# A change to a kernel

A Trainium2 kernel in Tile. Each change is traced through the code before it is run; then its result is given, and at the end why.

## The kernel

This version passes the check below. Parts that the changes do not touch are left out, as marked.

~~~python
import math
from contextlib import ExitStack
import concourse.bass as bass
import concourse.tile as tile
from concourse import mybir
from concourse._compat import with_exitstack
from concourse.bass import ds
from concourse.masks import make_identity
F32 = mybir.dt.float32
I32 = mybir.dt.int32
AF = mybir.ActivationFunctionType
ALU = mybir.AluOpType
AX = mybir.AxisListType
PSUM = bass.MemoryType.PSUM
DRAM = bass.MemoryType.DRAM
P = 128
CH = 56
JB = 7
NJ = 4
S, V = 64, 32
F = S + 3 * V
EPS = 1e-5
NEG = -1.0e30
GR = 8
WN = 64
WC = 3
WM = 32
HW = 42
# ... lines 29 to 34 stand in the diff
    ap = ap.unsqueeze(axis)
# ... lines 36 to 39 left out
def kernel_body(ctx: ExitStack, tc: tile.TileContext, t: dict, out: bass.AP):
    nc = tc.nc
# ... lines 42 to 48 stand in the diff
    NROWS = NP + P
    NCH = NIT * CH
    NG = NCH // GR
    NW = 2 * NG
# ... lines 53 to 58 stand in the diff
    make_identity(nc, ident)
    before = const.tile([P, P], F32, name="before")
# ... lines 61 to 73 left out
    vec.tensor_copy(trash, trash_i)
# ... lines 75 to 83 stand in the diff
        return w
    def load_scaled(pool_, src, rows, cols, name, scale):
        w = load(pool_, src, rows, cols, name)
# ... lines 87 to 95 left out
    def load_top(pool_, src, rows, cols, name):
        w = pool_.tile([P, cols], F32, name=name)
        vec.memset(w, 0.0)
        nc.sync.dma_start(w[0:rows, :], src)
        return w
# ... lines 101 to 104 left out
    late = dram.tile([NIT * P, CH], F32, name="late")
    sh_l1 = dram.tile([NIT * P, CH * 4], F32, name="sh_l1")
    late0 = dram.tile([NCH, P], F32, name="late0")
# ... lines 108 to 113 stand in the diff
    tab_w = {0: [(4, HW)], 1: [(1, 192)], 2: [(4, 161)], 3: [(4, 160)]}
    tabs = {
        l: [[dram.tile([n, NROWS, w], F32, name=f"tab{l}_{k}_{n}") for n, w in tab_w[l]] for k in range(tab_n[l])]
        for l in range(4)
    }
    with tc.tile_pool(name="prep", bufs=1) as prep:
# ... lines 120 to 153 left out
        with tc.tile_pool(name="prep_ps", bufs=2, space=PSUM) as ps, tc.tile_pool(name="prep_sb", bufs=3) as sb:
            for c in range(0, NCH, P):
                m = min(P, NCH - c)
                pt = ps.tile([P, P], F32, name="pt")
# ... lines 158 to 174 left out
    with tc.tile_pool(name="win", bufs=1) as sb, tc.tile_pool(name="winp", bufs=1, space=PSUM) as ps:
# ... lines 176 to 218 left out
        def highest(b0, n, K):
# ... lines 220 to 223 left out
            while step < n:
                vec.tensor_copy(hi[1 - i][:, 0:step], hi[i][:, 0:step])
                vec.tensor_tensor(hi[1 - i][:, step:], hi[i][:, step:], hi[i][:, 0 : n - step], ALU.max)
                step, i = step * 2, 1 - i
# ... lines 228 to 233 left out
        def spread(x, n):
            pw = ps.tile([P, 2, 1024], F32, name="pw")
            for i in range(2):
                for lo in range(0, n, 512):
# ... lines 238 to 250 stand in the diff
        b0 = bad[:, 0, 0:NW0]
        vec.tensor_copy(d, di.rearrange("p a c -> p (a c)"))
        vec.tensor_copy(b0, d[0:1, 0:NCH:WC])
# ... lines 254 to 263 left out
        nb = sb.tile([P, NCH], F32, name="nb")
        for q in range(WC):
            m = -(-(NCH - q) // WC)
            dq = d[:, q:NCH:WC]
            bq, sq = nb[:, 0:m], r[:, 0:m]
            vec.tensor_sub(bq, dq, pw[:, 0, 0:m])
            vec.tensor_scalar(sq, bq, 0.0, None, ALU.is_lt)
# ... lines 271 to 277 stand in the diff
        b0 = bad[:, 0, :]
# ... lines 279 to 300 left out
        nb = sb.tile([P, NCH], F32, name="nb")
# ... lines 302 to 311 left out
        nb = sb.tile([P, NCH], F32, name="nb")
# ... lines 313 to 319 left out
        for c in range(0, NCH, P):
            m = min(P, NCH - c)
            pt = ps.tile([P, P], F32, name="pt")
            pe.transpose(pt[0:m, :], d[:, c : c + m], ident)
# ... lines 324 to 333 stand in the diff
            st = sb.tile([P, NJ, 6], F32, name=name + "_st", bufs=2)
            self.mv = sb.tile([P, NJ, 2], F32, name=name + "_mv", bufs=2)
            self.rs = sb.tile([P, NJ], F32, name=name + "_rs", bufs=2)
            for j in range(m):
                vec.bn_stats(st[:, j, :], y[:, j, :])
                vec.bn_aggr(self.mv[:, j, :], st[:, j, :])
        def root(self):
            act.activation(self.rs[:, 0 : self.m], self.rs[:, 0 : self.m], AF.Sqrt)
        def scale(self, y, o):
            vec.reciprocal(self.rs[:, 0 : self.m], self.rs[:, 0 : self.m])
            for j in range(self.m):
# ... lines 345 to 355 stand in the diff
        first, last = 2, 6
# ... lines 357 to 362 stand in the diff
            pass
        def turn(self, i):
            pass
# ... lines 366 to 372 stand in the diff
                vec.tensor_scalar(norm.rs[:, 0:m], norm.mv[:, 0:m, 1], EPS, None, ALU.add)
# ... lines 374 to 377 left out
        def y(self, b):
            if ("y", b) not in self.at:
                self.at["y", b] = self.sb.tile([P, NJ, F], F32, name="y", bufs=3)
            return self.at["y", b]
    class Sums(Post):
        def __init__(self, sb, ps, w, l):
            super().__init__(sb, ps, w)
# ... lines 385 to 411 stand in the diff
                o = xs[:, at : at + n * m].rearrange("p (i w) -> p i w", i=n)
                ts = [self.at["tb", b, k, 0][:, i, j * w : j * w + m] for k in range(2)]
                vec.tensor_add(o, ts[0], ts[1])
        def turn(self, i):
            if self.l == 1:
                return
            xs, w = self.at.pop(("xs", i)), self.w
            n = len(w)
            if self.l == 2:
                c = self.at["c", i] = self.sb.tile([P, 2], F32, name="c", bufs=4)
                vec.tensor_scalar(c[:, 0:1], xs[:, 448:449], 1.0, None, ALU.max)
# ... lines 423 to 432 stand in the diff
                    pe.transpose(pt[0:m, k, :], xs[:, lo : lo + m], ident)
                act.copy(xt[:, k0 : k0 + full, :], pt[:, 0:full, :])
                if full < len(part):
# ... lines 436 to 446 stand in the diff
                pe.matmul(po[:, at : at + c], xt[0:m, k, :], m_w, start=first, stop=last)
                n = max(n, at + c)
            sk = self.at["sk", b][:, j, :]
            if l == 2:
                c = self.at.pop(("c", i))
                vec.tensor_scalar(c[:, 0:1], po[:, F : F + 1], c[:, 1:2], None, ALU.mult)
                vec.scalar_tensor_tensor(self.y(b)[:, j, :], po[:, 0:F], c[:, 0:1], sk, ALU.mult, ALU.add)
# ... lines 454 to 460 stand in the diff
                    vec.tensor_add(y, y, x)
            else:
                o = self.at["sk", b][:, 0:m, :]
# ... lines 464 to 475 left out
            super().end(b, k)
# ... lines 477 to 491 stand in the diff
                mx = sb.tile([P, 4, NJ], F32, name="mx", bufs=2)[:, :, 0:m]
# ... lines 493 to 509 left out
            if q == min(3, m - 1):
                av = self.at["av", b] = sb.tile([P, NJ, F], F32, name="av", bufs=3)
                s_ = av[:, 0:m, 0:S].rearrange("p j (h a) -> p h j a", h=4)
                v_ = av[:, 0:m, S:F].rearrange("p j (h a) -> p h j a", h=4)
# ... lines 514 to 532 stand in the diff
                v_rs, mean = v_.rs[:, 0:m], v_.mv[:, 0:m, 0]
                vec.tensor_mul(v_rs, mean, mean)
                vec.tensor_add(v_rs, v_rs, v_.mv[:, 0:m, 1])
                vec.tensor_scalar(v_rs, v_rs, 3.0, EPS, ALU.mult, ALU.add)
                s_.root()
# ... lines 538 to 544 stand in the diff
                xn = self.y(b)[:, 0:m, :]
                s_.scale(x[:, :, 0:S], xn[:, :, 0:S])
                vec.tensor_mul(xn[:, :, 0:S], xn[:, :, 0:S], bc(w["gamma_s"], 1, m))
                vec.tensor_add(xn[:, :, 0:S], xn[:, :, 0:S], bc(w["beta_s"], 1, m))
                vec.reciprocal(v_.rs[:, 0:m], v_.rs[:, 0:m])
                vec.tensor_mul(xn[:, :, S:F], x[:, :, S:F], bc(v_.rs[:, 0:m], 2, 3 * V))
                vec.tensor_mul(xn[:, :, S:F], xn[:, :, S:F], bc(w["gamma_v3"], 1, m))
# ... lines 552 to 581 stand in the diff
                self.at["f", b] = (
                    self.sb.tile([P, NJ, F], F32, name="f", bufs=2),
# ... lines 584 to 590 stand in the diff
            if ss == 96:
                k_, p_ = (x.rearrange("p (a c) -> p a c", a=2) for x in (k[:, j, :], po))
                pairs.append((k_, p_[:, :, 0:96]))
            else:
                pairs += [(k[:, j, 0:ss], po[:, 0:ss]), (k[:, j, ss:], po[:, ss + F : ss + 256])]
            for o, p_ in pairs:
                if l == 1:
                    act.copy(o, p_)
# ... lines 599 to 625 stand in the diff
                    post.turn(i - T)
                if 0 <= i - D < J:
                    pre.turn(i - D)
                if 0 <= i - T - 1 < J:
# ... lines 630 to 641 stand in the diff
        def wv(lo):
# ... lines 643 to 668 left out
        at = 0
# ... lines 670 to 683 left out
    class Pair23:
# ... lines 685 to 688 left out
        def __init__(self, l, w, sb, ps, ns, gi, rel, y, e_at, rows, prs, os):
            self.l, self.w, self.sb, self.ps, self.ns = l, w, sb, ps, ns
            self.gi, self.rel, self.y, self.e_at, self.rows, self.prs, self.os = gi, rel, y, e_at, rows, prs, os
            self.n = sum(ns)
            self.mate, self.paired = None, False
            self.halves = [h for h in range(2) if ns[h]]
# ... lines 695 to 712 left out
        def load(self):
            self.f = self.sb.tile([P, 2 * WC, F], F32, name="f", bufs=3)
            for c in range(self.n):
# ... lines 716 to 722 stand in the diff
                    pe.matmul(ph[:, q], w["w1"][0:k, :], self.e[0:k, q], start=True, stop=True)
            self.hid = self.sb.tile([P, WC * P], F32, name="hid", bufs=2)
            act.activation(self.hid[:, 0:m], ph[:, 0:m], AF.Silu, scale=w["hs"])
        def weights(self):
            w, w_z = self.w["w2"], self.w["w2z"]
            wn = w.shape[-1]
# ... lines 729 to 744 left out
                on = self.sb.tile([P, 2 * WC, WM], F32, name="on", bufs=2)
# ... lines 746 to 771 left out
# ... lines 772 to 778 stand in the diff
# ... lines 779 to 791 left out
        def write(self, h):
            tab = tabs[self.l][h][0]
# ... lines 794 to 800 stand in the diff
            ts = [sb.tile([P, 2 * WC, nb * V + (l == 2)], F32, name=f"pr{i}") for i in range(k)]
# ... lines 802 to 806 left out
        def rows_of(sb, k):
            ts = [sb.tile([P, 161 if l == 2 else 160], F32, name=f"o{i}") for i in range(k)]
            if l == 2:
                for x in ts:
# ... lines 811 to 823 stand in the diff
                        q = slice(c0, c0 + sum(ns))
                        def e_at(c, n, c0=c0):
                            return t[ft][:, (c0 + c) * P : (c0 + c + n) * P]
                        rows = win0B[:, 2 * s : 2 * s + 2]
# ... lines 828 to 833 left out
                    load = x1.load() if x1 else iter(())
# ... lines 835 to 851 left out
                    if x6 and 1 in x6.halves:
# ... lines 853 to 861 stand in the diff
            nc.sync.dma_start(far, late0e[rows, :])
# ... lines 863 to 866 left out
            at = io.tile([P, 1], F32, name="at")
# ... lines 868 to 879 left out
            for c0 in range(0, CH, 2 * WC):
# ... lines 881 to 892 left out
                for h in x.halves:
# ... lines 894 to 899 stand in the diff
            self.xts, self.zs, self.lvs = {}, {}, {}
            self.dst, self.rel, self.sh, self.e_at, self.src, self.srow, self.sc = dst, rel, sh, e_at, src, srow, sc
            self.tables = tables
        def load(self):
            sb, H = self.sb, GR // 2
            self.r = sb.tile([P, GR, P], I32, name="nodes", bufs=2)
            srow = self.srow.rearrange("o (c j) -> o c j", j=P)
            for c in range(0, GR, 2):
                yield nc.sync.dma_start(self.r[:, c : c + 2, :], srow[:, c : c + 2, :].to_broadcast([P, 2, P]))
            self.xw = sb.tile([P, F], F32, name="xw", bufs=3)
            if self.rel is None:
                _, base = nc.values_load_multi_w_load_instructions(
                    self.sc[0], engines=(mybir.EngineType.SP,), min_val=0, max_val=NP
                )
                self.dn = sb.tile([P, H * P], I32, name="dn", bufs=2)
                for h in range(2):
                    q = slice(h * WN, (h + 1) * WN)
                    nc.sync.dma_start(self.xw[q, :], feat[2][ds(base[h], WN), :])
                    yield nc.sync.dma_start(self.dn[q, :], self.dst(h).to_broadcast([WN, H * P]))
            else:
                gather(self.xw, feat[2][:, :], self.sc[0])
            self.e = sb.tile([P, H * P], F32, name="e", bufs=2)
            for h in range(2):
                yield nc.sync.dma_start(self.e[h * S : (h + 1) * S, :], self.e_at(h))
        def masks(self):
            sb, H = self.sb, GR // 2
            self.same = sb.tile([P, GR, P], F32, name="same", bufs=5)
# ... lines 927 to 931 left out
                on = sb.tile([P, H, 2, WN], F32, name="on", bufs=1)
# ... lines 933 to 936 left out
                pt = self.ps.tile([P, 512], F32, name="ph", bufs=1)
# ... lines 938 to 951 left out
            ph = self.ps.tile([P, 512], F32, name="ph", bufs=1)
# ... lines 953 to 959 left out
            pf = [self.ps.tile([P, 512], F32, name="pf", bufs=2)[:, 0 : F + 224] for h in range(2)]
# ... lines 961 to 972 left out
            pt = self.ps.tile([P, 3, P], F32, name="pt", bufs=2)
            for k in range(3):
                pe.transpose(pt[:, k, :], self.tp[:, c, k * P : (k + 1) * P], ident)
            self.xts[c] = self.sb.tile([P, 3, P], F32, name="xt", bufs=3)
# ... lines 977 to 994 left out
            po = self.ps.tile([P, 2, 256], F32, name="po", bufs=1)
# ... lines 996 to 1009 left out
    def edge_loop1(w, res):
        H = GR // 2
        tables = [x[0][0] for x in tabs[1]]
        with tc.tile_pool(name="sb1", bufs=2) as sb, tc.tile_pool(name="ps1", bufs=2, space=PSUM) as ps:
# ... lines 1014 to 1085 left out
            at = io.tile([P, 1], F32, name="at")
# ... lines 1087 to 1119 left out
        def __init__(self, w, sb, ps, n, k, radial, dst, gi, y, yc, ids, node_idx, rows, tps):
            self.w, self.sb, self.ps, self.n, self.np = w, sb, ps, n, n // 2
            self.k, self.radial, self.dst = k, radial, dst
            self.gi, self.y, self.yc, self.ids, self.node_idx = gi, y, yc, ids, node_idx
            self.rows, self.tps = rows, tps
            self.first, self.radial_next = True, None
            self.t, self.z, self.pa = {}, {}, {}
            self.f = self.xt = self.th = self.q = self.val = self.a = self.pz = self.po = None
            self.groups = [(g, c) for g, c in enumerate(ORDER0) if c < n]
# ... lines 1129 to 1132 left out
        def nodes(self):
            self.fw = self.sb.tile([P, F], F32, name="fw", bufs=4)
            gather(self.fw, feat[1][:, :], self.node_idx)
        def masks(self):
            self.on = self.sb.tile([P, 2, P], F32, name="on", bufs=3)
# ... lines 1138 to 1141 left out
            self.off = self.sb.tile([P, 2, P], F32, name="off", bufs=4)
# ... lines 1143 to 1185 left out
        def turned(self, c):
            if self.xt is None:
                self.xt = self.sb.tile([P, 3, WC0, P], F32, name="xt", bufs=2)
            act.copy(self.xt[:, :, c, :], self.t[c][:, 0 : 3 * P].rearrange("p (k e) -> p k e", k=3))
# ... lines 1190 to 1270 left out
                self.keep = sb.tile([P, 1], F32, name="keep", bufs=1)
# ... lines 1272 to 1282 left out
            self.py = self.sb.tile([P, WC0, 4, S], F32, name="py", bufs=2)
# ... lines 1284 to 1348 left out
        def __init__(self, sb, yb, parts, m):
            self.sb, self.yb, self.parts, self.m = sb, yb, parts, m
            self.yr = None
        def load(self, k):
            m = self.m
            if k not in self.parts:
                return
            if self.yr is None:
                self.y = next(self.yb)
                self.yr = self.sb.tile([P, self.y.shape[1], P], F32, name="yr", bufs=3)
            e, y = self.parts[k]
            for h in range(2):
                nc.scalar.dma_start(self.yr[32 * k + 16 * h : 32 * k + 16 * h + 16, 0:m, :], e)
            nc.scalar.dma_start(self.y[32 * k : 32 * k + 16, 0:m, :], y.to_broadcast([16, m, P]))
# ... lines 1363 to 1367 left out
        def __init__(self, sb, dst, m):
            self.sb, self.dst, self.m = sb, dst, m
        def load(self):
            n = self.dst[0].shape[1]
            self.dn = self.sb.tile([P, self.m, P], self.dst[0].dtype, name="dn", bufs=2)
            for g in range(4):
                nc.sync.dma_start(self.dn[32 * g : 32 * g + 32, 0:n, :], self.dst[g % 2].to_broadcast([32, n, P]))
# ... lines 1375 to 1388 left out
    def edge_loop0(w, res):
        with tc.tile_pool(name="sb0", bufs=1) as sb, tc.tile_pool(name="ps0", bufs=1, space=PSUM) as ps:
# ... lines 1391 to 1402 left out
            R = 4
# ... lines 1404 to 1421 left out
            NST = NCH // WC0
# ... lines 1423 to 1521 left out
        with tc.tile_pool(name="r_ps", bufs=1, space=PSUM) as ps:
# ... lines 1523 to 1528 left out
        with tc.tile_pool(name="r_sb", bufs=1) as sb:
# ... lines 1530 to 1538 left out
    res = resident(ctx.enter_context(tc.tile_pool(name="resident", bufs=1)))
    with ExitStack() as c0:
        wp = c0.enter_context(tc.tile_pool(name="w0", bufs=1))
        with tc.tile_pool(name="nodes0", bufs=2) as sb, tc.tile_pool(name="nodes0p", bufs=2, space=PSUM) as ps:
# ... lines 1543 to 1568 left out
            for k in range(3):
                q = slice(k * V, (k + 1) * V)
                nc.sync.dma_start(m3[96:P, k, 96:P], wv[S:96, :])
# ... lines 1572 to 1582 stand in the diff
            vec.memset(al, 0.0)
# ... lines 1584 to 1660 left out
        w1, w2 = {1: ("W_fc1", "W_fc2"), 2: ("Wfc1", "Wfc2"), 3: ("fc_w1", "fc_w2")}[l]
        nin, wn = (16, 192) if l == 2 else (64, 224)
        a = wp.tile([2 * nin, P], F32, name="w1")
        vec.memset(a, 0.0)
        b = wp.tile([P, wn], F32, name="w2")
# ... lines 1666 to 1699 left out
    def out_weights(wp, l):
# ... lines 1701 to 1705 left out
        rows = 448 if l == 2 else 640
# ... lines 1707 to 1709 left out
        def put(row, src, lo, scale=None):
            m, c = src.shape
            while m:
                k, p = row // P, row % P
                q = min(m, P - p)
                at = big[p : p + q, k, lo : lo + c]
                nc.sync.dma_start(at, src[0:q, :])
                if scale is not None:
                    vec.tensor_scalar(at, at, scale, None, ALU.mult)
                src, row, m = src[q:, :], row + q, m - q
# ... lines 1720 to 1734 left out
        else:
# ... lines 1736 to 1741 left out
                    vectors(at, 96, P, 3 - i - j, -1.0 if (j - i) % 3 == 1 else 1.0)
# ... lines 1743 to 1749 stand in the diff
            2: ("L2_gnn_Wl1_0", "L2_gnn_Wl1_1", "L2_gnn_Wsc0", "L2_gnn_Wsc1", s8, s32),
# ... lines 1751 to 1761 stand in the diff
                q = slice((i + 1) * V, (i + 2) * V)
                nc.sync.dma_start(v_[q, h * 3 * V + i * V : h * 3 * V + (i + 1) * V], t[x])
        if l != 1:
# ... lines 1765 to 1795 stand in the diff
    "L0_gnn_Wg", "L0_gnn_w2_ss", "L0_gnn_w2_sv", "L0_gnn_w2_vs", "L0_gnn_w2_vv0", "L0_gnn_w2_vv1",
    "L0_gnn_Ws_vlin", "L0_gnn_Wv_vlin", "L0_gnn_Wps", "L0_gnn_Wpv", "L1_gnn_W_skip0", "L1_gnn_W_skip1",
# ... lines 1798 to 1811 left out
    def padded(a, rows, value=0):
# ... lines 1813 to 1843 left out
    res = np.empty((n, F), got.dtype)
    res[:, order] = got[:n]
    return res
~~~

## The check

Each version is built for the chip and then run in the instruction-level simulator with its race detector on. The run must end, and the outputs must be finite and agree with the reference within bounds. A version can fail by a data race, a semaphore race, a deadlock, NaN or inf, wrong values, a read of memory that it has not written, or a refusal by the build. The simulator fills memory that was never written with NaN and refuses most reads of bytes that still belong to an earlier tile. Tile gives a tile its slot at its first write; tiles of one tag take their slots in the order in which the code first writes them, while other ready work may be reordered; a deadlock over slots is found when the kernel is built.

## Change 1, to the kernel above

~~~diff
--- before.py
+++ after.py
@@ -29,6 +29,7 @@
 WC0 = 4
 WM0 = 16
 ORDER0 = (0, 1, 2, 3)
+LAG = 6
 FAR = 1.0e6
 R2, R3 = 1.0 / math.sqrt(2.0), 1.0 / math.sqrt(3.0)
 def bc(ap, axis, n):
@@ -42,7 +43,23 @@
     vec, act, pe, pool = nc.vector, nc.scalar, nc.tensor, nc.gpsimd
     NP = t["x"].shape[0]
     J = NP // P
-    blocks = [(j, min(NJ, J - j)) for j in range(0, J, NJ)]
+    sizes = [NJ] * ((J - 6) // NJ)
+    while sum(sizes) < J:
+        left = J - sum(sizes)
+        sizes.append(2 if left > 4 else 1)
+    class Grid:
+        def __init__(self, n):
+            self.n = n
+            self.blocks = [(sum(n[:b]), m) for b, m in enumerate(n)]
+            self.place = [(b, j) for b, m in enumerate(n) for j in range(m)]
+        def parts(self, b):
+            j0, m = self.blocks[b]
+            return [(j - j0, k, slice(j * P, (j + k) * P)) for j, k in fine.blocks if j0 <= j < j0 + m]
+    fine = Grid(sizes)
+    coarse = Grid([min(NJ, J - j) for j in range(0, J, NJ)])
+    blocks = fine.blocks
+    def by_part(d):
+        return d.rearrange("(p j) w -> p j w", p=P)
     E = t["src_row"].shape[1]
     NIT = E // (P * CH)
     TRASH = NP
@@ -53,6 +70,10 @@
     NBLK = -(-(NP + WN) // WN)
     NW0 = -(-NCH // WC)
     NBLK0 = NP // WM
+    def late_at(b):
+        j0, m = blocks[b]
+        c = NCH if b == len(blocks) - 1 else min(NCH, -(-(j0 + m) * P * NCH // NP) + 2 * WC)
+        return (c - 1) // (2 * WC) + LAG
     const = ctx.enter_context(tc.tile_pool(name="const", bufs=1))
     dram = ctx.enter_context(tc.tile_pool(name="dram", bufs=1, space=DRAM))
     ident = const.tile([P, P], F32, name="ident")
@@ -75,9 +96,21 @@
     ones = const.tile([P, 1], F32, name="ones")
     vec.memset(ones, 1.0)
     X = const.tile([P, J, F], F32, name="X")
-    nc.sync.dma_start(X, t["x"].rearrange("(p j) f -> p j f", p=P))
     A = const.tile([P, J], F32, name="A")
-    nc.sync.dma_start(A, t["node_vec1"].rearrange("(p j) o -> p (j o)", p=P))
+    n_full = sizes.count(NJ)
+    q = n_full * NJ
+    nc.sync.dma_start(
+        X[:, 0:q, :].rearrange("p (b j) f -> p b (j f)", j=NJ),
+        t["x"][0 : q * P, :].rearrange("(b p j) f -> p b (j f)", p=P, j=NJ),
+    )
+    nc.sync.dma_start(
+        A[:, 0:q].rearrange("p (b j) -> p b j", j=NJ),
+        t["node_vec1"][0 : q * P, :].rearrange("(b p j) o -> p b (j o)", p=P, j=NJ),
+    )
+    for b in range(n_full, len(blocks)):
+        j0, m = blocks[b]
+        nc.sync.dma_start(X[:, j0 : j0 + m, :], by_part(t["x"][j0 * P : (j0 + m) * P, :]))
+        nc.sync.dma_start(A[:, j0 : j0 + m], t["node_vec1"][j0 * P : (j0 + m) * P, :].rearrange("(p j) o -> p (j o)", p=P))
     def load(pool_, src, rows, cols, name):
         w = pool_.tile([rows, cols], F32, name=name)
         nc.sync.dma_start(w, src)
@@ -108,6 +141,7 @@
     late0e = dram.tile([NIT * P, CH], F32, name="late0e")
     y_rows = dram.tile([NCH, P], F32, name="y_rows")
     feat = [dram.tile([NROWS if i in (1, 2) else NP, F], F32, name=f"feat{i}") for i in range(5)]
+    x_old = dram.tile([P, J, F], F32, name="x_old")
     skip_w = {1: 192, 2: 160, 3: 192}
     skip = {l: dram.tile([NP, w], F32, name=f"skip{l}") for l, w in skip_w.items()}
     tab_n = {0: 3, 1: 3, 2: 2, 3: 2}
@@ -238,13 +272,15 @@
                     hi = min(n, lo + 512)
                     pe.matmul(pw[:, i, lo:hi], one, x[:, i, lo:hi], start=True, stop=True)
             return pw
-        def outside():
+        def outside(early=None):
             vec.tensor_scalar(r, d, float(NP - 1), None, ALU.is_lt)
             vec.tensor_mul(a, a, r)
             vec.tensor_scalar(d, d, FAR, None, ALU.add)
             vec.tensor_mul(d, d, a)
             vec.tensor_scalar(d, d, -FAR, None, ALU.add)
             vec.tensor_reduce(s, a, AX.X, ALU.max)
+            if early is not None:
+                vec.tensor_tensor(s, s, early, ALU.max)
             pe.matmul(pn, s, ones, start=True, stop=True)
             vec.tensor_scalar(n, pn, 1.0, float(NIT), ALU.min, ALU.mult)
         bad = sb.tile([1, 2, NCH], F32, name="bad")
@@ -271,7 +307,16 @@
             vec.tensor_scalar(bq, bq, float(WM), None, ALU.is_ge)
             vec.tensor_add(bq, bq, sq)
             vec.tensor_tensor(a[:, q:NCH:WC], bq, bd[:, 0:m], ALU.max)
-        outside()
+        early = sb.tile([P, 1], F32, name="early")
+        for b, (j0, m) in enumerate(blocks):
+            c = min(NCH, (late_at(b) - LAG + 1) * 2 * WC)
+            nxt = min(NCH, (late_at(b + 1) - LAG + 1) * 2 * WC) if b + 1 < len(blocks) else NCH
+            if c < nxt:
+                pool.memset(nb[:, c:nxt], float((j0 + m) * P))
+        pool.memset(nb[:, 0 : min(NCH, (late_at(0) - LAG + 1) * 2 * WC)], 0.0)
+        vec.tensor_tensor(r, d, nb, ALU.is_lt)
+        vec.tensor_reduce(early, r, AX.X, ALU.max)
+        outside(early)
         vec.tensor_copy(todo0, n)
         nc.sync.dma_start(late0e.rearrange("(a p) c -> p a c", p=P), d.rearrange("p (a c) -> p a c", a=NIT))
         bad = sb.tile([1, 2, NCH], F32, name="bad")
@@ -324,10 +369,6 @@
             dt = sb.tile([P, P], F32, name="dt")
             vec.tensor_copy(dt[0:m, :], pt[0:m, :])
             nc.sync.dma_start(late0[c : c + m, :], dt[0:m, :])
-    def node_rows(d):
-        return d.rearrange("(p j) w -> p j w", p=P)
-    def flat_rows(d):
-        return d.rearrange("(p j) w -> p (j w)", p=P)
     class Norm:
         def __init__(self, sb, y, m, name="ln"):
             self.m = m
@@ -345,11 +386,20 @@
                 vec.tensor_scalar(
                     o[:, j, :], y[:, j, :], self.mv[:, j, 0:1], self.rs[:, j : j + 1], ALU.subtract, ALU.mult
                 )
+    class Banks:
+        def __init__(self, ps, shared=0):
+            self.ps, self.shared, self.grid = ps, shared, fine if shared else coarse
+        def get(self, name, bufs):
+            if self.shared:
+                name, bufs = "nodes", self.shared
+            return self.ps.tile([P, 512], F32, name=name, bufs=bufs)
+        def tiles(self, name, bufs, n):
+            return self.get(name, bufs)[:, 0 : n * P].rearrange("p (k e) -> p k e", e=P)
     def turned(sb, ps, x, name):
-        pt = ps.tile([P, 2, P], F32, name=name, bufs=1)
+        pt = ps.tiles(name, 1, 2)
         pe.transpose(pt[:, 0, :], x[:, 0:P], ident)
         pe.transpose(pt[:, 1, :], x[:, F - P : F], ident)
-        xt = sb.tile([P, 2, P], F32, name=name + "_t", bufs=3)
+        xt = sb.tile([P, 2, P], F32, name=name + "_t", bufs=2 if ps.shared else 3)
         act.copy(xt, pt)
         return xt
     class Post:
@@ -357,6 +407,7 @@
         def __init__(self, sb, ps, w):
             self.sb, self.ps, self.w = sb, ps, w
             self.at = {}
+            self.lean, self.grid = ps.shared > 0, ps.grid
         def load(self, b):
             pass
         def begin(self, i):
@@ -366,7 +417,7 @@
         def out(self, i):
             pass
         def end(self, b, k):
-            j0, m = blocks[b]
+            j0, m = self.grid.blocks[b]
             y = self.y(b)[:, 0:m, :]
             if k == 2:
                 norm = self.at["n", b] = Norm(self.sb, y, m)
@@ -385,27 +436,29 @@
             self.l = l
             self.cols = {1: 192, 2: 449, 3: 640}[l]
         def load(self, b):
-            l, (j0, m) = self.l, blocks[b]
+            l, (j0, m) = self.l, self.grid.blocks[b]
             for k in range(tab_n[l]):
                 for q, x in enumerate(tabs[l][k]):
                     n, w = x.shape[0], x.shape[2]
-                    o = self.sb.tile([P, n, NJ * w], F32, name=f"tb{q}", bufs={1: 9, 2: 6, 3: 6}[l])
-                    rows = x[:, 0:NP, :].rearrange("i (p j) w -> p i (j w)", p=P)
-                    nc.sync.dma_start(o[:, :, 0 : m * w], rows[:, :, j0 * w : (j0 + m) * w])
+                    o = self.sb.tile([P, n, NJ * w], F32, name=f"tb{q}", bufs=2 if self.lean else {1: 9, 2: 6, 3: 6}[l])
+                    for at, k_, q_ in self.grid.parts(b):
+                        rows = x[:, q_, :].rearrange("i (p j) w -> p i (j w)", p=P)
+                        nc.sync.dma_start(o[:, :, at * w : (at + k_) * w], rows)
                     self.at["tb", b, k, q] = o
             w = skip_w[l]
-            sk = self.sb.tile([P, NJ, w], F32, name="sk", bufs=4)
-            nc.sync.dma_start(sk[:, 0:m, :], node_rows(skip[l])[:, j0 : j0 + m, :])
+            sk = self.sb.tile([P, NJ, w], F32, name="sk", bufs=3 if self.lean else 4)
+            for at, k_, q_ in self.grid.parts(b):
+                nc.sync.dma_start(sk[:, at : at + k_, :], by_part(skip[l][q_, :]))
             self.at["sk", b] = sk
         def begin(self, i):
-            l, b, j = self.l, i // NJ, i % NJ
+            l, (b, j) = self.l, self.grid.place[i]
             if l == 1:
-                m = blocks[b][1]
+                m = self.grid.blocks[b][1]
                 o = self.at["sk", b][:, 0:m, :].rearrange("p j w -> p (j w)")
                 for k in range(min(j, 3), 3 if j == m - 1 else min(j + 1, 3)):
                     vec.tensor_add(o, o, self.at["tb", b, k, 0][:, 0, 0 : m * 192])
                 return
-            xs = self.at["xs", i] = self.sb.tile([P, self.cols], F32, name="xs", bufs=4)
+            xs = self.at["xs", i] = self.sb.tile([P, self.cols], F32, name="xs", bufs=2 if self.lean else 4)
             w = tabs[l][0][0].shape[2]
             for at, i, m in {2: [(288, slice(0, 1), 161), (0, slice(1, 4), 96)], 3: [(0, slice(0, 4), 160)]}[l]:
                 n = i.stop - i.start
@@ -423,10 +476,10 @@
                 vec.reciprocal(c[:, 0:1], c[:, 0:1])
                 vec.tensor_mul(c[:, 0:1], c[:, 0:1], A[:, i : i + 1])
                 vec.tensor_mul(c[:, 1:2], c[:, 0:1], c[:, 0:1])
-            xt = self.at["xt", i] = self.sb.tile([P, n, P], F32, name="xt", bufs=3)
+            xt = self.at["xt", i] = self.sb.tile([P, n, P], F32, name="xt", bufs=2 if self.lean else 3)
             for k0 in range(0, n, 4):
                 part = w[k0 : k0 + 4]
-                pt = self.ps.tile([P, 4, P], F32, name="pt", bufs=3)
+                pt = self.ps.tiles("pt", 3, 4)
                 full = sum(m == P or lo + P <= self.cols for lo, m, *_ in part)
                 for k, (lo, m, *_) in enumerate(part):
                     m = P if k < full else m
@@ -436,11 +489,11 @@
                     m = part[-1][1]
                     act.copy(xt[0:m, k0 + full, :], pt[0:m, full, :])
         def out(self, i):
-            l, b, j = self.l, i // NJ, i % NJ
+            l, (b, j) = self.l, self.grid.place[i]
             if l == 1:
                 return
             xt = self.at.pop(("xt", i))
-            po = self.ps.tile([P, 512], F32, name="po", bufs=2)
+            po = self.ps.get("po", 2)
             n = 0
             for k, (lo, m, m_w, at, first, last) in enumerate(self.w):
                 c = m_w.shape[-1]
@@ -454,7 +507,7 @@
             else:
                 vec.scalar_tensor_tensor(sk, po[:, 0:n], A[:, i : i + 1], sk, ALU.mult, ALU.add)
         def end(self, b, k):
-            j0, m = blocks[b]
+            j0, m = self.grid.blocks[b]
             x, y = X[:, j0 : j0 + m, :], self.y(b)[:, 0:m, :]
             if self.l == 2:
                 if k == 1:
@@ -477,15 +530,16 @@
     class Heads(Post):
         first = 5
         def load(self, b):
-            j0, m = blocks[b]
+            j0, m = self.grid.blocks[b]
             for k in range(tab_n[0]):
                 o = self.sb.tile([P, 4, NJ, HW], F32, name="tb", bufs=3 * tab_n[0])
-                rows = tabs[0][k][0][:, 0:NP, :].rearrange("i (p j) w -> p i j w", p=P)
-                nc.sync.dma_start(o[:, :, 0:m, :], rows[:, :, j0 : j0 + m, :])
+                for at, k_, q_ in self.grid.parts(b):
+                    rows = tabs[0][k][0][:, q_, :].rearrange("i (p j) w -> p i j w", p=P)
+                    nc.sync.dma_start(o[:, :, at : at + k_, :], rows)
                 self.at["tb", b, k] = o
         def begin(self, i):
-            sb, b, q = self.sb, i // NJ, i % NJ
-            j0, m = blocks[b]
+            sb, (b, q) = self.sb, self.grid.place[i]
+            j0, m = self.grid.blocks[b]
             ts = [self.at["tb", b, k][:, :, 0:m, :] for k in range(tab_n[0])]
             t0 = ts[0]
             if q == 0:
@@ -514,19 +568,21 @@
                 vec.tensor_mul(s_, t0[:, :, :, 0:16], bc(t0[:, :, :, 40], 3, 16))
                 vec.tensor_mul(v_, t0[:, :, :, 16:40], bc(t0[:, :, :, 40], 3, 24))
         def turn(self, i):
-            self.at["xt", i] = turned(self.sb, self.ps, self.at["av", i // NJ][:, i % NJ, :], "pt")
+            b, j = self.grid.place[i]
+            self.at["xt", i] = turned(self.sb, self.ps, self.at["av", b][:, j, :], "pt")
         def out(self, i):
             xt = self.at.pop(("xt", i))
-            po = self.ps.tile([P, 512], F32, name="po", bufs=2)
+            b, j = self.grid.place[i]
+            po = self.ps.get("po", 2)
             pe.matmul(po[:, 0:S], xt[:, 0, :], self.w["ps"], start=True, stop=True)
             pe.matmul(po[:, S:F], xt[:, 1, :], self.w["pv"], start=True, stop=True)
-            vec.scalar_tensor_tensor(self.y(i // NJ)[:, i % NJ, :], X[:, i, :], 2.0, po[:, 0:F], ALU.mult, ALU.add)
+            vec.scalar_tensor_tensor(self.y(b)[:, j, :], X[:, i, :], 2.0, po[:, 0:F], ALU.mult, ALU.add)
     class Norm0(Post):
         first, last = 0, 5
         def begin(self, i):
-            b, q = i // NJ, i % NJ
+            b, q = self.grid.place[i]
             if q == 0:
-                j0, m = blocks[b]
+                j0, m = self.grid.blocks[b]
                 x = X[:, j0 : j0 + m, :]
                 s_, v_ = Norm(self.sb, x[:, :, 0:S], m), Norm(self.sb, x[:, :, S:F], m, "lv")
                 vec.tensor_scalar(s_.rs[:, 0:m], s_.mv[:, 0:m, 1], EPS, None, ALU.add)
@@ -538,7 +594,7 @@
                 v_.root()
                 self.at["n", b] = s_, v_
         def end(self, b, k):
-            w, (j0, m) = self.w, blocks[b]
+            w, (j0, m) = self.w, self.grid.blocks[b]
             if k == 0:
                 s_, v_ = self.at.pop(("n", b))
                 x = X[:, j0 : j0 + m, :]
@@ -552,30 +608,34 @@
     class Pre0:
         def __init__(self, sb, ps, w, post):
             self.sb, self.ps, self.w, self.post, self.at = sb, ps, w, post, {}
+            self.grid = ps.grid
         def turn(self, i):
-            self.at["xt", i] = turned(self.sb, self.ps, self.post.y(i // NJ)[:, i % NJ, :], "pq")
+            b, j = self.grid.place[i]
+            self.at["xt", i] = turned(self.sb, self.ps, self.post.y(b)[:, j, :], "pq")
         def out(self, i):
-            w, b, j = self.w, i // NJ, i % NJ
+            w, (b, j) = self.w, self.grid.place[i]
             xt = self.at.pop(("xt", i))
             if j == 0:
                 self.at["f", b] = self.sb.tile([P, 2, NJ, F], F32, name="f", bufs=3)
-            po = self.ps.tile([P, 2, F], F32, name="pf", bufs=2)
+            po = self.ps.get("pf", 2)[:, 0 : 2 * F].rearrange("p (k f) -> p k f", k=2)
             for k in range(2):
                 pe.matmul(po[:, k, 0:S], xt[:, 0, :], w["s"][k], start=True, stop=True)
                 pe.matmul(po[:, k, S:F], xt[:, 1, :], w["v"][k], start=True, stop=True)
             act.copy(self.at["f", b][:, :, j, :], po)
         def store(self, b):
-            j0, m = blocks[b]
+            j0, m = self.grid.blocks[b]
             f = self.at.pop(("f", b))
             for k in range(2):
-                nc.sync.dma_start(node_rows(feat[k][0:NP, :])[:, j0 : j0 + m, :], f[:, k, 0:m, :])
+                for at, k_, q_ in self.grid.parts(b):
+                    nc.sync.dma_start(by_part(feat[k][q_, :]), f[:, k, at : at + k_, :])
     class Pre:
         def __init__(self, sb, ps, l, w):
             self.sb, self.ps, self.l, self.w, self.at = sb, ps, l, w, {}
+            self.grid = ps.grid
         def turn(self, i):
             self.at["xt", i] = turned(self.sb, self.ps, X[:, i, :], "pq")
         def out(self, i):
-            w, l, b, j = self.w, self.l, i // NJ, i % NJ
+            w, l, (b, j) = self.w, self.l, self.grid.place[i]
             ss = skip_w[l] - 3 * V
             xt = self.at.pop(("xt", i))
             if j == 0:
@@ -584,7 +644,7 @@
                     self.sb.tile([P, NJ, ss + 3 * V], F32, name="k", bufs=2),
                 )
             f, k = self.at["f", b]
-            po = self.ps.tile([P, 512], F32, name="pf", bufs=2)
+            po = self.ps.get("pf", 2)
             pe.matmul(po[:, 0 : ss + S], xt[:, 0, :], w["s"], start=True, stop=True)
             pe.matmul(po[:, ss + S : ss + 256], xt[:, 1, :], w["v"], start=True, stop=True)
             pairs = [(f[:, j, :], po[:, ss : ss + F])]
@@ -599,27 +659,32 @@
                 else:
                     act.activation(o, p_, AF.Copy, scale=A[:, i : i + 1])
         def store(self, b):
-            l, (j0, m) = self.l, blocks[b]
+            l, (j0, m) = self.l, self.grid.blocks[b]
             f, k = self.at.pop(("f", b))
-            nc.sync.dma_start(node_rows(feat[l + 1][0:NP, :])[:, j0 : j0 + m, :], f[:, 0:m, :])
-            nc.sync.dma_start(node_rows(skip[l])[:, j0 : j0 + m, :], k[:, 0:m, :])
+            for at, k_, q_ in self.grid.parts(b):
+                nc.sync.dma_start(by_part(feat[l + 1][q_, :]), f[:, at : at + k_, :])
+                nc.sync.dma_start(by_part(skip[l][q_, :]), k[:, at : at + k_, :])
     class Result:
+        def __init__(self, ps):
+            self.grid = ps.grid
         def turn(self, i):
             pass
         def out(self, i):
             pass
         def store(self, b):
-            j0, m = blocks[b]
-            nc.sync.dma_start(node_rows(out)[:, j0 : j0 + m, :], X[:, j0 : j0 + m, :])
+            j0, m = self.grid.blocks[b]
+            for at, k_, q_ in self.grid.parts(b):
+                nc.sync.dma_start(by_part(out[q_, :]), X[:, j0 + at : j0 + at + k_, :])
     def node_phase(post, pre):
+        grid = post.grid
         T = post.first
         D = NJ - 1 + T + 1 + post.last
         with tc.manual_schedule():
             for b in range(2):
                 post.load(b)
             for i in range(J + D + 2):
-                if i % NJ == 0 and i // NJ + 2 < len(blocks):
-                    post.load(i // NJ + 2)
+                if i < J and grid.place[i][1] == 0 and grid.place[i][0] + 2 < len(grid.blocks):
+                    post.load(grid.place[i][0] + 2)
                 if i < J:
                     post.begin(i)
                 if 0 <= i - T < J:
@@ -630,12 +695,41 @@
                     post.out(i - T - 1)
                 if 0 <= i - D - 1 < J:
                     pre.out(i - D - 1)
-                for b, (j0, m) in enumerate(blocks):
+                for b, (j0, m) in enumerate(grid.blocks):
                     k = i - (j0 + m - 1 + T + 1) - 1
                     if 0 <= k < 6:
                         post.end(b, k)
                     if i == j0 + m - 1 + D + 1:
                         pre.store(b)
+    class Woven:
+        def __init__(self, post, pre):
+            self.ops = {}
+            for b, (j0, m) in enumerate(blocks):
+                s = late_at(b)
+                gap = late_at(b + 1) - s if b + 1 < len(blocks) else m
+                off = [j * max(gap, m) // m for j in range(m)]
+                self.put(s, self.keep, b)
+                self.put(s, post.load, b)
+                for j in range(m):
+                    for k, f in enumerate((post.begin, post.turn, post.out)):
+                        self.put(s + 1 + off[j] + k, f, j0 + j)
+                s += off[-1] + 4
+                for k in range(6):
+                    self.put(s + k, post.end, b, k)
+                s += 6
+                for j in range(m):
+                    for k, f in enumerate((pre.turn, pre.out)):
+                        self.put(s + off[j] + k, f, j0 + j)
+                self.put(s + off[-1] + 2, pre.store, b)
+            self.n = max(self.ops) + 1
+        def put(self, s, f, *args):
+            self.ops.setdefault(s, []).append((f, args))
+        def keep(self, b):
+            j0, m = blocks[b]
+            nc.sync.dma_start(x_old[:, j0 : j0 + m, :], X[:, j0 : j0 + m, :])
+        def step(self, s):
+            for f, args in self.ops.get(s, ()):
+                f(*args)
     def products(sb, f, w, sh, tp, G):
         fs, fv = f[:, :, 0:S], f[:, :, S:F].rearrange("p g (i c) -> p g i c", i=3)
         vb = tp[:, :, P : P + 192].rearrange("p g (i c) -> p g i c", i=3)
@@ -716,7 +810,7 @@
                 yield gather(self.f[:, c, :], feat[self.l + 1][:, :], self.gi[:, c : c + 1])
         def hidden(self):
             w, m = self.w, self.ns[0] * P
-            ph = self.ps.tile([P, 512], F32, name="ph", bufs=2)
+            ph = self.ps.tile([P, 512], F32, name="ph", bufs=1)
             lo = self.ns[1] * P
             for q, k in ((slice(0, lo), 2 * w["nin"]), (slice(lo, m), w["nin"])):
                 if q.start < q.stop:
@@ -772,7 +866,7 @@
         def sums(self, h):
             nb, parts = self.BLOCKS[self.l]
             m = nb * V + (self.l == 2)
-            pa = self.ps.tile([P, 512], F32, name="pa", bufs=3)
+            pa = self.ps.tile([P, 512], F32, name="pa", bufs=2)
             for c in range(self.ns[h]):
                 q = h * WC + c
                 pe.matmul(pa[:, 0:m], self.oy[:, q, :], self.pr[:, q, 0:m], start=c == 0, stop=c == self.ns[h] - 1)
@@ -794,7 +888,7 @@
             nc.sync.dma_start(tab[:, ds(self.base[h], WM), :], self.o[h])
         def add_to(self, h):
             scatter_rows4(self.sb, tabs[self.l][h], self.rows[h], self.o[h], ALU.add)
-    def edge_loop23(l, w, res):
+    def edge_loop23(l, w, res, nodes):
         ft = {2: "es16T", 3: "ef64T"}[l]
         def rotating(sb, k):
             nb = Pair23.BLOCKS[l][0]
@@ -811,13 +905,17 @@
                     vec.memset(x, 0.0)
             while True:
                 yield from ts
-        with tc.tile_pool(name=f"sb{l}", bufs=1) as sb, tc.tile_pool(name=f"ps{l}", bufs=1, space=PSUM) as ps:
+        with ExitStack() as c0:
+            sb = c0.enter_context(tc.tile_pool(name=f"sb{l}", bufs=1))
+            ps = c0.enter_context(tc.tile_pool(name=f"ps{l}", bufs=1, space=PSUM))
+            nsb = c0.enter_context(tc.tile_pool(name=f"nodes_in{l}", bufs=2))
+            woven = Woven(*nodes(nsb, Banks(ps, 2)))
             prs = rotating(sb, 3)
             os = rows_of(sb, 8)
             xs = []
             NPAIR = -(-NW0 // 2)
             with tc.manual_schedule():
-                for s in range(NPAIR + 6):
+                for s in range(max(NPAIR + LAG, woven.n)):
                     if s < NPAIR:
                         c0 = s * 2 * WC
                         ns = [max(0, min(WC, NCH - c0 - h * WC)) for h in range(2)]
@@ -853,9 +951,11 @@
                         x6.write(1)
                     for _ in load:
                         pass
-        with ExitStack() as c2:
+                    woven.step(s)
+        with ExitStack() as c1:
             n = nc.values_load(todo0[0:1, 0:1], min_val=0, max_val=NIT)
-            it = c2.enter_context(tc.For_i(0, n, 1))
+            it = c1.enter_context(tc.For_i(0, n, 1))
+            c2 = c1.enter_context(ExitStack())
             io = c2.enter_context(tc.tile_pool(name=f"late{l}", bufs=1))
             rows = ds(it * P, P)
             far = io.tile([P, CH], F32, name="far")
@@ -894,6 +994,11 @@
                     x.sums(h)
                 for h in x.halves:
                     x.add_to(h)
+            c2.close()
+            nc.sync.dma_start(X, x_old)
+            sb = c1.enter_context(tc.tile_pool(name=f"again{l}", bufs=2))
+            ps = c1.enter_context(tc.tile_pool(name=f"againp{l}", bufs=1, space=PSUM))
+            node_phase(*nodes(sb, Banks(ps)))
     class Group1:
         def __init__(self, w, sb, ps, dst, rel, sh, e_at, src, srow, sc, tables, tps):
             self.w, self.sb, self.ps, self.tps = w, sb, ps, tps
@@ -1572,11 +1677,12 @@
                 nc.sync.dma_start(m3[0:S, 1, q], wv[0:S, :])
                 nc.sync.dma_start(m3[q, 2, q], wv[96:P, :])
             wg = load(wp, t["L0_gnn_Wg"], S, V, "w_g")
-            pt = ps.tile([P, 2, P], F32, name="pq", bufs=1)
+            ps = Banks(ps)
+            pt = ps.tiles("pq", 1, 2)
             pe.transpose(pt[0:S, 0, 0:96], m[0:96, 0:S], ident[0:96, 0:96])
             wvt = wp.tile([S, 96], F32, name="w_vt")
             act.copy(wvt, pt[0:S, 0, 0:96])
-            po = ps.tile([P, 2, F], F32, name="pf", bufs=2)
+            po = ps.get("pf", 2)[:, 0 : 2 * F].rearrange("p (k f) -> p k f", k=2)
             pe.matmul(po[0:96, 0, 0:V], wvt, wg, start=True, stop=True)
             act.copy(m[0:96, S:96], po[0:96, 0, 0:V])
             al = wp.tile([P, S], F32, name="w_alpha")
@@ -1743,7 +1849,7 @@
             vec.tensor_scalar(big[:, :, 0:96], big[:, :, 0:96], 0.25 / math.sqrt(96.0), None, ALU.mult)
             vec.tensor_scalar(big[:, :, 96:192], big[:, :, 96:192], 0.25 / math.sqrt(128.0), None, ALU.mult)
         return [(k * P, min(P, rows - k * P), big[0 : min(P, rows - k * P), k, :], 0, k == 0, k == nk - 1) for k in range(nk)]
-    def node_weights(wp, l):
+    def node_weights(wp, l, tag=""):
         s8, s32 = 0.125, 1.0 / math.sqrt(32.0)
         fs, fv, ks, kv, a, b = {
             1: ("L1_gnn_W_nl0", "L1_gnn_W_nl1", "L1_gnn_W_skip0", "L1_gnn_W_skip1", 1.0, 1.0),
@@ -1751,11 +1857,11 @@
             3: ("L3_gnn_lin1_ws", "L3_gnn_lin1_wv", "L3_gnn_sc_ws", "L3_gnn_sc_wv", s8, s32),
         }[l]
         ss = skip_w[l] - 3 * V
-        s_ = wp.tile([P, ss + S], F32, name="w_s")
+        s_ = wp.tile([P, ss + S], F32, name="w_s" + tag)
         vec.memset(s_, 0.0)
         nc.sync.dma_start(s_[0:S, 0:ss], t[ks])
         nc.sync.dma_start(s_[0:S, ss:], t[fs])
-        v_ = wp.tile([P, 6 * V], F32, name="w_v")
+        v_ = wp.tile([P, 6 * V], F32, name="w_v" + tag)
         vec.memset(v_, 0.0)
         for h, x in enumerate((fv, kv)):
             for i in range(3):
@@ -1765,31 +1871,31 @@
             vec.tensor_scalar(s_, s_, a, None, ALU.mult)
             vec.tensor_scalar(v_, v_, b, None, ALU.mult)
         return {"s": s_, "v": v_}
-    for l in (1, 2, 3):
-        with tc.tile_pool(name=f"w{l}", bufs=1) as wp:
-            with tc.tile_pool(name=f"nodes{l}", bufs=2) as sb, tc.tile_pool(
-                name=f"nodes{l}p", bufs=2, space=PSUM
-            ) as ps:
-                if l == 1:
-                    pv = wp.tile([P, 3 * V], F32, name="wpv")
-                    vec.memset(pv, 0.0)
-                    for h in range(4):
-                        for k in range(3):
-                            q = V + h * 24 + k * 8
-                            nc.sync.dma_start(pv[q : q + 8, k * V : (k + 1) * V], t["L0_gnn_Wpv"][h * 8 : (h + 1) * 8, :])
-                    w0 = {"ps": load_top(wp, t["L0_gnn_Wps"], S, S, "wps"), "pv": pv}
-                else:
-                    wo = out_weights(wp, l - 1) if l == 3 else None
-                w = node_weights(wp, l)
-                we = edge_weights(wp, l)
-                post = Heads(sb, ps, w0) if l == 1 else Sums(sb, ps, wo, l - 1)
-                node_phase(post, Pre(sb, ps, l, w))
-            edge_loop1(we, res) if l == 1 else edge_loop23(l, we, res)
-    with tc.tile_pool(name="w4", bufs=1) as wp, tc.tile_pool(name="nodes4", bufs=2) as sb, tc.tile_pool(
-        name="nodes4p", bufs=2, space=PSUM
-    ) as ps:
-        wo = out_weights(wp, 3)
-        node_phase(Sums(sb, ps, wo, 3), Result())
+    with tc.tile_pool(name="w1", bufs=1) as wp:
+        with tc.tile_pool(name="nodes1", bufs=2) as sb, tc.tile_pool(name="nodes1p", bufs=2, space=PSUM) as ps:
+            pv = wp.tile([P, 3 * V], F32, name="wpv")
+            vec.memset(pv, 0.0)
+            for h in range(4):
+                for k in range(3):
+                    q = V + h * 24 + k * 8
+                    nc.sync.dma_start(pv[q : q + 8, k * V : (k + 1) * V], t["L0_gnn_Wpv"][h * 8 : (h + 1) * 8, :])
+            w0 = {"ps": load_top(wp, t["L0_gnn_Wps"], S, S, "wps"), "pv": pv}
+            w = node_weights(wp, 1)
+            we = edge_weights(wp, 1)
+            ps = Banks(ps)
+            node_phase(Heads(sb, ps, w0), Pre(sb, ps, 1, w))
+        edge_loop1(we, res)
+    with tc.tile_pool(name="w2", bufs=1) as wp:
+        with tc.tile_pool(name="nodes2", bufs=2) as sb, tc.tile_pool(name="nodes2p", bufs=2, space=PSUM) as ps:
+            w = node_weights(wp, 2)
+            we = edge_weights(wp, 2)
+            ps = Banks(ps)
+            node_phase(Sums(sb, ps, None, 1), Pre(sb, ps, 2, w))
+        wo, wn = out_weights(wp, 2), node_weights(wp, 3, "n")
+        edge_loop23(2, we, res, lambda sb, ps: (Sums(sb, ps, wo, 2), Pre(sb, ps, 3, wn)))
+    with tc.tile_pool(name="w3", bufs=1) as wp:
+        we, wo = edge_weights(wp, 3), out_weights(wp, 3)
+        edge_loop23(3, we, res, lambda sb, ps: (Sums(sb, ps, wo, 3), Result(ps)))
 _WEIGHTS = [
     "L0_gnn_gamma_s", "L0_gnn_beta_s", "L0_gnn_gamma_v", "L0_gnn_Ws_src", "L0_gnn_Wv_src", "L0_gnn_Ws_dst",
     "L0_gnn_Wv_dst", "L0_gnn_W_rbf", "L0_gnn_W_alpha", "L0_gnn_alpha_dot", "L0_gnn_Ws_val", "L0_gnn_Wv_val",
~~~

### Trace

1. The hunks, in order.
 - `LAG`; `sizes`, `Grid`, `fine`, `coarse`, `by_part`, `late_at`: new node blocks and row-to-partition order.
 - `X` and `A` loads: one DMA for the full blocks, then one per small block.
 - `x_old`: new DRAM tile.
 - `outside(early)` and the `early` test: use `nb`, `r`, `d`, `s`.
 - `Banks`: PSUM tags, either the old names or one shared tag `nodes`.
 - `Post`, `Sums`, `Heads`, `Norm0`, `Pre0`, `Pre`, `Result`: grid lookups, DMAs by part, lean slot counts.
 - `Woven`: node work keyed by edge-loop step.
 - `Pair23`: `ph` 2 to 1, `pa` 3 to 2.
 - `edge_loop23`: weaving, and a redo inside the late loop.
 - Main program: layers unrolled, tag `"n"` for the second node weights.

2. Do fine blocks ever straddle a coarse one? For J=40, `(J-6)//NJ` is 8, so 32 columns in fours; left 8 gives 2, 2, 1, 1, 1, 1. Coarse 32..35 is 2+2 and 36..39 is four ones. Left 7 gives 2,2,1,1,1; left 6 gives 2,1,1,1,1; left 9 gives 2,2,2,1,1,1. Every group of four is filled exactly, so `parts` covers each coarse block.

3. Is the row order consistent? `X` loads block b as row j0·128 + p·m + j. `feat`, `skip`, `tabs` and `out` all go through `q_` with `p=P` on the same fine slices. The edge code addresses rows by node number, so the permutation lives only in SBUF and in `x_old`, and every visitor agrees.

4. The `early` test. `late_at(b) - LAG` is the pair step holding chunk c-1, so `(… + 1) * 2 * WC` is the first chunk not yet written. `nb` gets 0 before the first limit and `(j0+m)*P` between limits. For the last block c is NCH and nothing is set. Limits rise with b, so every column of `nb` is written. `r = d < nb` runs before `outside` alters `d`; `a` is untouched. A hit raises `s`, hence `n = NIT`, and forces the redo. Operands are fp32 SBUF on VectorE, and the memsets are SBUF on GpSimd. Closed.

5. Does the woven load follow its table writes? NPAIR is (NCH-1)//6 + 1. A pair made at step s is written as `x6` at s+6, shown by `x6.write(1)` and the old bound `NPAIR + 6`; `woven.step(s)` comes after that line. The last block loads at NPAIR+5, the last write step. Later writes to the same table have dynamic offsets and come after the read in code, so Tile orders them as a write after read. The window bases and the zero fill of the tables stand in lines left out.

6. PSUM of the edge loop: `ph` loses one bank, `pa` loses one, `nodes` adds two; net zero. `[P, 512]` fp32 is 2 KiB, one bank as the Trainium skill gives it. `turn` takes a bank and frees it at `act.copy`; `out` takes one and frees it at the vector or act reads. Two halves take two `pa`, one each. In the redo `Banks(ps)` asks 3+2+1+2 = 8 banks after `c2.close()`, the old sum.

7. Can the lean slots wait on later code? `tb0` has 2 slots and each block uses 2, so `load(b+1)` needs the last `begin` of b issued first. That `begin` is at s+1+off[-1]; with gap ≥ m, off[-1] ≤ gap-1, so it falls no later than `late_at(b+1)` and sits earlier in that step's list. With gap < m it would come later. The degree is not printed; a window of 384 edges over 32 rows suggests about 16 edges per node, that is 2.67 steps per column. Then gap is 10 or 11 for 4 to 4, 5 or 6 for 4 to 2, 2 or 3 for 2 to 1, 1 or 2 for the last. All are ≥ m; the descending `sizes` exist for this.

8. `f` and `k` of `Pre`, 2 slots, first written at s+off[-1]+11, stored at s+2·off[-1]+12. Steady m=4, gap 11, off 0,2,5,8: written s+19, stored s+28; two blocks on is far later. Tail 4,2,2,1,1,1,1: last four-block with gap 6 has off[-1]=4, stored s+20; the second 2-block starts near s+10, writing at s+22 or so. First 2-block with gap 6: off 3, stored s+18; two on starts s+8, writes s+19. Ones: stored s+12, two on at s+15 or later. All hold.

9. A tail of 4,2,1 (J mod 4 = 2) is tighter: gap 6 stores at s+20 while two on starts s+8 and writes at s+19, one step too soon. That needs J of that residue and the six-step gap; J is not printed, so it stays a risk and not a finding.

10. `y`, 3 slots, tail of ones: written s+3, last used by about s+9; three blocks on is 7 or 8 steps later, so first written s+10 or more. `Norm`, 2 slots: written s+6, read to about s+8, two on at least 4 steps later. `xs`, `xt`, `pq_t` live one step, and older blocks come first in each list, so two slots suffice.

11. The late loop. `X` is copied to `x_old` by `keep` before `end` changes it, for every block. `dma_start(X, x_old)` restores it each trip. The redo reads `tabs[l]` and `skip[l]` and writes `feat[4]`, `skip[3]` or `out`; gathers read `feat[l+1]`, which for l=2 is `feat[3]`. No feedback, so repeats are harmless. `c0` being reassigned does not disturb the `with`.

12. Space: the node tiles in the edge loop add roughly 55 to 65 KiB per partition (`tb0` 2×10304 B, `sk`, `y`, `f`, `k`, `xt`). The edge tiles and `resident` are left out, so no total can be formed.

13. Weighing: no printed line shows a certain fault. The riskiest new access is the woven `post.load` of tables still being filled, closed by `early` together with `LAG` and the redo. The residual risks are a slot cycle at an unlucky J and SBUF space. Forecast: the version passes.

Verdict before the run: it passes the check (chance of passing: 69 in 100).

### Result

The version passed the check. It also gave the right result on a Trainium2 chip.

## Why change 1 passed

A near version deadlocked:

~~~text
DeadlockException: Deadlock detected!
Tile ln_mv_1559 (needed by I-1562, InstBNStatsAggregate from kernel.py::372) is waiting for a slot of tag 'ln_mv' (without tag= or offset=, a tile's tag is its name) of pool 'nodes0' (bufs=2); all of that tag's slots are held by ln_mv_1478, ln_mv_1531.
Tile pq_1610 (needed by I-1611, InstMatmult from kernel.py::392) is waiting for a slot of tag 'pq' (without tag= or offset=, a tile's tag is its name) of pool 'nodes0p' (bufs=1); all of that tag's slots are held by pq_1574.
If the tiles on a line above must be live at the same time, raise bufs= for their tag or give some of them another tag.
  line 1927, in kernel: with tile.TileContext(nc) as tc:
~~~

From that version to this one (the hunks that bear on the fault; 12 others are left out):

~~~diff
--- before.py
+++ after.py
@@ -48,9 +48,17 @@
         left = J - sum(sizes)
         sizes.append(2 if left > 4 else 1)
-    blocks = [(sum(sizes[:b]), m) for b, m in enumerate(sizes)]
-    place = [(b, j) for b, m in enumerate(sizes) for j in range(m)]
-    def rows_of_block(d, b):
-        j0, m = blocks[b]
-        return d[j0 * P : (j0 + m) * P, :].rearrange("(p j) w -> p j w", p=P)
+    class Grid:
+        def __init__(self, n):
+            self.n = n
+            self.blocks = [(sum(n[:b]), m) for b, m in enumerate(n)]
+            self.place = [(b, j) for b, m in enumerate(n) for j in range(m)]
+        def parts(self, b):
+            j0, m = self.blocks[b]
+            return [(j - j0, k, slice(j * P, (j + k) * P)) for j, k in fine.blocks if j0 <= j < j0 + m]
+    fine = Grid(sizes)
+    coarse = Grid([min(NJ, J - j) for j in range(0, J, NJ)])
+    blocks = fine.blocks
+    def by_part(d):
+        return d.rearrange("(p j) w -> p j w", p=P)
     E = t["src_row"].shape[1]
     NIT = E // (P * CH)
@@ -381,5 +389,5 @@
     class Banks:
         def __init__(self, ps, shared=0):
-            self.ps, self.shared = ps, shared
+            self.ps, self.shared, self.grid = ps, shared, fine if shared else coarse
         def get(self, name, bufs):
             if self.shared:
@@ -400,5 +408,5 @@
             self.sb, self.ps, self.w = sb, ps, w
             self.at = {}
-            self.lean = ps.shared > 0
+            self.lean, self.grid = ps.shared > 0, ps.grid
         def load(self, b):
             pass
@@ -570,7 +581,7 @@
         first, last = 0, 5
         def begin(self, i):
-            b, q = place[i]
+            b, q = self.grid.place[i]
             if q == 0:
-                j0, m = blocks[b]
+                j0, m = self.grid.blocks[b]
                 x = X[:, j0 : j0 + m, :]
                 s_, v_ = Norm(self.sb, x[:, :, 0:S], m), Norm(self.sb, x[:, :, S:F], m, "lv")
@@ -584,5 +595,5 @@
                 self.at["n", b] = s_, v_
         def end(self, b, k):
-            w, (j0, m) = self.w, blocks[b]
+            w, (j0, m) = self.w, self.grid.blocks[b]
             if k == 0:
                 s_, v_ = self.at.pop(("n", b))
@@ -656,7 +673,9 @@
             pass
         def store(self, b):
-            j0, m = blocks[b]
-            nc.sync.dma_start(rows_of_block(out, b), X[:, j0 : j0 + m, :])
+            j0, m = self.grid.blocks[b]
+            for at, k_, q_ in self.grid.parts(b):
+                nc.sync.dma_start(by_part(out[q_, :]), X[:, j0 + at : j0 + at + k_, :])
     def node_phase(post, pre):
+        grid = post.grid
         T = post.first
         D = NJ - 1 + T + 1 + post.last
@@ -677,5 +696,5 @@
                 if 0 <= i - D - 1 < J:
                     pre.out(i - D - 1)
-                for b, (j0, m) in enumerate(blocks):
+                for b, (j0, m) in enumerate(grid.blocks):
                     k = i - (j0 + m - 1 + T + 1) - 1
                     if 0 <= k < 6:
~~~

The fragile place is `node_phase`, whose delays are counted in columns while its slots are counted in blocks. `Norm0` writes `ln_mv` in `begin` at step j0. With `first` 0, `end(b, 0)`, which calls `s_.scale` and reads it, comes at j0+m+1, after `begin` within a step.

With four columns the next writes fall at j0+4 and j0+8 and the read at j0+5, so two slots suffice. With one-column blocks the third write falls at j0+2, before that step's `end` frees the first: three live tiles, two slots. The printed `sizes` meets this already at a two-column block followed by two of one column: its read and the third write both fall at j0+3.

The near version used one block list everywhere, and its message says this: `ln_mv_1559` waits while `ln_mv_1478` and `ln_mv_1531` hold both slots of `nodes0`. The `pq` wait is likely a consequence, through ScalarE work queued behind that norm.

Here `self.grid = ps, shared, fine if shared else coarse` gives unshared phases `coarse`; `node_phase` and `Norm0` read that grid, and `parts` splits only the DMAs. The kernel before the change used blocks of `NJ`, with a shorter one only at the end, and was safe alike. The rule, tiles live at once within `bufs`, comes from the message; the step counts come from the code.

The trace in hindsight. The forecast was right, but no step tests the slots of `node_phase`, where the near version broke. Step 2 shows only that `parts` covers each coarse block, and step 6, for `node_phase`, counts only the redo's PSUM banks; neither asks why `coarse` exists. Steps 7 to 10 test the slots of `Woven`, a different schedule; their recounted numbers stand. Step 7's 16 edges per node is a guess (384 edges over 32 rows alone gives 12), and steps 8 to 10 lean on it. Steps 5 and 12 name left-out lines; step 10's norm reads rest on them too. The result settles, for the tested J, step 9's doubt about a slot cycle and step 12's about space; other J are not run.

To carry over. When a change makes blocks smaller under a schedule whose delays are counted in columns, recount for each per-block tag how many blocks lie between first write and last read, in every phase that shares the block list. Here one-column blocks need three `ln_mv` slots where four-column blocks need two.
